# A change to a kernel

A Trainium2 kernel in raw Bass. Each change is traced through the code before it is run; then its result is given, and at the end why.

## The reference

~~~python
import numpy as np
import jax
import jax.numpy as jnp
def _softmax(x, axis=-1):
    return jax.nn.softmax(x, axis=axis)
def _gelu(x):
    return jax.nn.gelu(x, approximate=True)
def _silu(x):
    return jax.nn.silu(x)
def _sigmoid(x):
    return jax.nn.sigmoid(x)
def _layernorm(x, axis=-1, eps=1e-05):
    m = jnp.mean(x, axis=axis, keepdims=True)
    v = jnp.var(x, axis=axis, keepdims=True)
    return (x - m) / jnp.sqrt(v + eps)
def _scatter_add(tgt, idx, src, axis=0):
    return tgt.at[idx].add(src)
def _segment_sum(src, seg, n):
    return jax.ops.segment_sum(src, seg, n)
kernel_name = 'mk_adj_preln_d1_adj_r2_ef0f2d'
def setup_inputs(seed: int=0):
    np.random.seed(seed)
    _w = jnp.asarray
    def _rec_inputs():
        import jax
        import jax.numpy as jnp
        _gk = jax.random.key(seed)
        x = -0.0005207 + 1.001 * jax.random.normal(jax.random.fold_in(_gk, 1), (8192, 128), jnp.float32)
        _w = (1.0 + jnp.arange(8192, dtype=jnp.float32)) ** (-0.5)
        _w = _w / _w.mean()
        _pij = jnp.clip(0.000244141 * _w[:, None] * _w[None, :], 0.0, 1.0)
        _a = jax.random.uniform(jax.random.fold_in(_gk, 2), (8192, 8192)) < _pij
        _a = jnp.logical_or(_a, jnp.eye(8192, dtype=bool))
        _af = _a.astype(jnp.float32)
        _af = _af * jax.random.uniform(jax.random.fold_in(_gk, 3), (8192, 8192), jnp.float32, 0.05, 1)
        adj = _af
        return (x, adj)
    x, adj = _rec_inputs()
    def _L0_gnn_setup():
        import jax, jax.numpy as jnp
        import numpy as np
        ALPHA = 0.1
        N, F = (8192, 128)
        key = jax.random.key(seed)
        k1, k2, k3 = jax.random.split(key, 3)
        x = jax.random.normal(k1, (N, F), dtype=jnp.float32)
        adj = jax.random.uniform(k2, (N, N), dtype=jnp.float32)
        h = jax.random.normal(k3, (N, F), dtype=jnp.float32)
        return {'x': x, 'adj': adj, 'h': h}
    _L0_gnn_all = _L0_gnn_setup()
    _L0_gnn_in = {k: v for k, v in _L0_gnn_all.items() if k in ('h',)}
    del _L0_gnn_all
    return {'x': x, 'adj': adj, 'L0_gnn_h': _L0_gnn_in['h']}
def reference(x, adj, L0_gnn_h):
    import jax
    import jax.numpy as jnp
    def _L0_gnn_ref(x, adj, h):
        import jax, jax.numpy as jnp
        import numpy as np
        ALPHA = 0.1
        N, F = (8192, 128)
        return (1.0 - ALPHA) * (adj @ x) + ALPHA * h
    h = jnp.maximum(_layernorm(x, axis=-1), 0.0)
    x = x + _L0_gnn_ref(h, adj, L0_gnn_h)
    return x
_drawn_inputs = setup_inputs
def setup_inputs(seed=0):
    import zlib
    import numpy as np
    out = dict(_drawn_inputs(seed))
    spreads = {}
    factors = {}
    for name, (base, spread) in spreads.items():
        noise = np.random.default_rng([zlib.crc32(name.encode()), seed]).standard_normal(out[name].shape)
        drawn = base * np.exp(spread * noise) if base else spread * noise
        out[name] = jnp.asarray(drawn.astype(out[name].dtype))
    for name, factor in factors.items():
        out[name] = (out[name] * factor).astype(out[name].dtype)
    return out
~~~

## The kernel

This version passes the check below.

~~~python
from contextlib import ExitStack
import concourse.bass as bass
from concourse import mybir
F32 = mybir.dt.float32
F32R = mybir.dt.float32r
ALU = mybir.AluOpType
ACT = mybir.ActivationFunctionType
ALPHA = 0.1
EPS = 1e-05
P = 128
BM = 512
TILES_U = 4
TILES_G = 8
WIDE = 3
RING = 8
X_RING = 4
PLAIN = (0, 4, 8, 12, 19, 32, 33, 34, 38, 42, 49, 53, 57)
SPLIT = tuple(k for k in range(64) if k not in PLAIN)
CHUNKS = len(SPLIT) // WIDE
PLAIN_AHEAD = (1, 1, 1, 1, 0, 1, 1, 1, 0, 1, 1, 1, 0, 1, 1, 1, 0)
FIRST = 11
COPIED = (2, 4, 6, 8, 10, 12, 14)
EARLY_AT = (0, 6, 12, 19, 27, 0, 7, 13)
EARLY = 31
BASE_AT = (11, 13)
SLOTS = 2
PARTS = 3
ROWS = 3
HALF = 4096.0
BELOW = 1.0 - 2.0 ** -13
def first_tile(c):
    return SPLIT[c * WIDE]
def plains_ahead(c):
    return range(sum(PLAIN_AHEAD[:c]), sum(PLAIN_AHEAD[:c + 1]))
def last_chunk(u):
    return max(min(c for c in range(CHUNKS) if k in SPLIT[c * WIDE:(c + 1) * WIDE] or
                   k in [PLAIN[p] for n in range(c + 1) for p in plains_ahead(n)])
               for k in range(u * TILES_U, (u + 1) * TILES_U))
def gnn_layer(nc, adj_t, x_t, h_t, out_t):
    GROUPS, F = x_t.shape[0], x_t.shape[1]
    BLOCKS, UNITS = adj_t.shape[0], adj_t.shape[1]
    KT = GROUPS * TILES_G
    BT = BM // P
    LAPS = UNITS // RING
    N_SPLIT = len(SPLIT)
    SPLIT_AT = [sum(k < g * TILES_G for k in SPLIT) for g in range(GROUPS + 1)]
    PLAIN_FIRST = first_tile(FIRST)
    assert F == P and UNITS * TILES_U == KT == len(PLAIN) + N_SPLIT and BLOCKS * BT == KT and UNITS % RING == 0
    assert TILES_G == 2 * TILES_U == 2 * BT and BLOCKS % 2 == 0 and N_SPLIT == CHUNKS * WIDE
    assert all(first_tile(c) + 2 == SPLIT[c * WIDE + 2] for c in range(CHUNKS)) and sum(PLAIN_AHEAD) == len(PLAIN)
    assert all(first_tile(c) // (RING * TILES_U) == (first_tile(c) + 2) // (RING * TILES_U) for c in range(CHUNKS))
    def chunk(i, c):
        return (i - 1) * CHUNKS + (CHUNKS - FIRST + c)
    def slot(odd, c):
        return (c + odd + FIRST) % SLOTS
    def reused(i, c, slots=SLOTS):
        return not (isinstance(i, int) and i == 0 and c < FIRST + slots)
    def a1_free(i, c):
        if c >= PARTS:
            return chunk(i, c) - PARTS + 1
        return chunk(i, c) - min(c - n for n in range(c - CHUNKS, 0) if (n + CHUNKS) % PARTS == c % PARTS) + 1
    def copies(i, c):
        before = sum(n < c for n in COPIED)
        late = sum(n >= FIRST for n in COPIED)
        if isinstance(i, int) and i == 0:
            return before - (len(COPIED) - late)
        return late + (i - 1) * len(COPIED) + before
    def unit_landed(i, u):
        return i * (16 * LAPS) + 16 * (u // RING + 1)
    with ExitStack() as ctx:
        def sb(name, shape, dt=F32):
            return ctx.enter_context(nc.sbuf_tensor(name, shape, dt))
        def sem(name):
            return ctx.enter_context(nc.semaphore(name))
        room = sb("room", [P, X_RING * TILES_G // BT, BM])
        plain_h = sb("plain_h", [P, len(PLAIN), F])
        h1_sb = sb("h1_sb", [P, N_SPLIT, F], F32R)
        h2_sb = sb("h2_sb", [P, N_SPLIT, F], F32R)
        e_sb = sb("e_sb", [P, N_SPLIT, F], F32R)
        adj_sb = sb("adj_sb", [P, RING * TILES_U, BM])
        early_h = sb("early_h", [P, EARLY, F])
        a1_sb = sb("a1_sb", [P, PARTS, WIDE, BM], F32R)
        a2_sb = sb("a2_sb", [P, SLOTS, WIDE, BM], F32R)
        d_sb = sb("d_sb", [P, SLOTS, WIDE, BM], F32R)
        touch = sb("touch", [P, BT])
        identity = sb("identity", [P, P])
        stats = sb("stats", [P, TILES_G, 6])
        mean2 = sb("mean2", [P, TILES_G])
        shift = sb("shift", [P, 2, TILES_G])
        gap = sb("gap", [P, TILES_G])
        gap2 = sb("gap2", [P, TILES_G])
        spread = sb("spread", [P, TILES_G])
        within = sb("within", [P, TILES_G])
        var = sb("var", [P, TILES_G])
        std = sb("std", [P, TILES_G])
        rough = sb("rough", [P, TILES_G])
        square = sb("square", [P, TILES_G])
        error = sb("error", [P, TILES_G])
        rstd = sb("rstd", [P, 2, TILES_G])
        large = ctx.enter_context(nc.psum_tensor("large", [P, BM], F32))
        small = ctx.enter_context(nc.psum_tensor("small", [P, BM], F32))
        lead = ctx.enter_context(nc.psum_tensor("lead", [P, SLOTS * WIDE, BM], F32R))
        def rows(g, k):
            return lead[:, (g + 1) % ROWS * 2 + k // BT, k % BT * F:(k % BT + 1) * F].bitcast(F32)
        base_sb, xrow_sb, out_sb = room[:, 0, :], room[:, 1, :], room[:, 2, :]
        def x_tile(g, k):
            return room[:, g % X_RING * 2 + k // BT, k % BT * P:(k % BT + 1) * P]
        def unsplit(k):
            if k in PLAIN:
                return plain_h[:, PLAIN.index(k), :]
            g = k // TILES_G
            return early_h[:, EARLY_AT[g] + SPLIT.index(k) - SPLIT_AT[g], :]
        def group_of(part, g):
            return part[:, SPLIT_AT[g]:SPLIT_AT[g + 1], :]
        def unsplit_of(g):
            return early_h[:, EARLY_AT[g]:EARLY_AT[g] + SPLIT_AT[g + 1] - SPLIT_AT[g], :]
        def adj_of(c, t0=0, t1=WIDE):
            at = first_tile(c) % (RING * TILES_U)
            return adj_sb[:, at + t0:at + t1, :]
        def lead_of(s, t0=0, t1=WIDE):
            return lead[:, s * WIDE + t0:s * WIDE + t1, :]
        begin_loaded = sem("begin_loaded")
        x_loaded = [sem(f"x_loaded{g}") for g in range(GROUPS)]
        adj_loaded = [sem(f"adj_loaded{j}") for j in range(RING)]
        rows_ready = sem("rows_ready")
        cleared = sem("cleared")
        identity_ready = sem("identity_ready")
        base_loaded = sem("base_loaded")
        unit_used = sem("unit_used")
        ln_step = sem("ln_step")
        stats_ready = sem("stats_ready")
        var_ready = sem("var_ready")
        std_ready = sem("std_ready")
        rstd_ready = sem("rstd_ready")
        scale_ready = sem("scale_ready")
        h_ready = sem("h_ready")
        h1_ready = sem("h1_ready")
        e_ready = sem("e_ready")
        h_split = sem("h_split")
        lead_ready = sem("lead_ready")
        a1_ready = sem("a1_ready")
        a1_copied = sem("a1_copied")
        a1_used = sem("a1_used")
        a2_dve = sem("a2_dve")
        a2_pool = sem("a2_pool")
        a2_used = sem("a2_used")
        d_ready = sem("d_ready")
        d_used = sem("d_used")
        base_scaled = sem("base_scaled")
        base_summed = sem("base_summed")
        large_taken = sem("large_taken")
        out_ready = sem("out_ready")
        stored = sem("stored")
        block = ctx.enter_context(nc.Block())
        @block.sync
        def _(sp):
            def load_x(g):
                if g >= X_RING:
                    sp.wait_ge(rows_ready, (g - X_RING + 1) * (TILES_G // BT))
                at = g % X_RING * 2
                sp.dma_start(room[:, at:at + 2, :], x_t[g]).then_inc(x_loaded[g], 16)
            def load_unit(i, u):
                at = u % RING * TILES_U
                sp.dma_start(adj_sb[:, at:at + TILES_U, :], adj_t[i, u]).then_inc(adj_loaded[u % RING], 16)
            def load_base(i, group, half):
                sp.dma_start(base_sb, h_t[i]).then_inc(base_loaded, 16)
                sp.dma_start(xrow_sb, x_t[group, :, half * BM:(half + 1) * BM]).then_inc(base_loaded, 16)
            def wait_for_room(i, u):
                j, v = (i, u - RING) if u >= RING else (i - 1, u + UNITS - RING)
                if isinstance(j, int) and j == 0 and (v + 1) * TILES_U <= PLAIN_FIRST:
                    sp.wait_ge(unit_used, v + 1)
                else:
                    sp.wait_ge(a2_used, chunk(j, last_chunk(v)) + 1)
            def store(i):
                sp.wait_ge(out_ready, i)
                sp.dma_start(out_t[i - 1], out_sb).then_inc(stored, 16)
            sp.dma_start(room[:, 0, :], x_t[0, :, 0:BM]).then_inc(begin_loaded, 16)
            sp.dma_start(room[:, 1, :], x_t[0, :, BM:2 * BM]).then_inc(x_loaded[0], 16)
            for u in range(UNITS):
                if u >= RING:
                    wait_for_room(0, u)
                load_unit(0, u)
                if u + 1 < GROUPS:
                    load_x(u + 1)
            sp.wait_ge(rows_ready, GROUPS * (TILES_G // BT))
            load_base(0, 0, 0)
            def load_block_unit(i, u, group, half):
                wait_for_room(i, u)
                load_unit(i, u)
                if u == RING + 4:
                    store(i)
                    load_base(i, group, half)
            for u in range(UNITS):
                load_block_unit(1, u, 0, 1)
            with sp.Fori(1, BLOCKS // 2) as pair:
                for u in range(UNITS):
                    load_block_unit(pair * 2, u, pair, 0)
                for u in range(UNITS):
                    load_block_unit(pair * 2 + 1, u, pair, 1)
            store(BLOCKS)
            sp.wait_ge(stored, 16 * (BLOCKS + 1))
        @block.gpsimd
        def _(pool):
            nc.gpsimd.memset(identity[:, :], 0.0).then_inc(cleared, 1)
            pool.wait_ge(cleared, 1)
            nc.gpsimd.affine_select(out=identity[:, :], in_=identity[:, :], compare_op=ALU.not_equal, fill=1.0,
                                    base=0, pattern=[[-1, P]], channel_multiplier=1).then_inc(identity_ready, 1)
            def scaled_cross_h(g):
                pool.wait_ge(e_ready, g + 1)
                part = group_of(e_sb, g)
                nc.gpsimd.tensor_scalar(part, part.bitcast(F32), HALF, 1.0, ALU.mult, ALU.mult).then_inc(h_split, 1)
            def trailing_parts(i, odd, c):
                s, n = slot(odd, c), chunk(i, c)
                base_at = BASE_AT[isinstance(i, int) and i == 0]
                if c == base_at:
                    pool.wait_ge(base_loaded, i * 32 + 32)
                pool.wait_ge(a1_ready, n + 1)
                if reused(i, c):
                    pool.wait_ge(a2_used, n - SLOTS + 1)
                nc.gpsimd.tensor_tensor(a2_sb[:, s, 1:WIDE, :], adj_of(c, 1),
                                        a1_sb[:, c % PARTS, 1:WIDE, :].bitcast(F32), ALU.subtract).then_inc(a2_pool, 1)
                if c == base_at:
                    nc.gpsimd.tensor_scalar(base_sb, base_sb, ALPHA, 1.0,
                                            ALU.mult, ALU.mult).then_inc(base_scaled, 1)
                if c == base_at + 1:
                    pool.wait_ge(base_scaled, i + 1)
                    nc.gpsimd.tensor_tensor(base_sb, base_sb, xrow_sb,
                                            ALU.add).then_inc(base_summed, 1)
            def whole_block(i, odd):
                for c in range(CHUNKS):
                    trailing_parts(i, odd, c)
            for g in range(GROUPS):
                scaled_cross_h(g)
            for c in range(FIRST, CHUNKS):
                trailing_parts(0, 0, c)
            with pool.Fori(0, BLOCKS // 2 - 1) as pair:
                whole_block(pair * 2 + 1, 1)
                whole_block(pair * 2 + 2, 0)
            whole_block(BLOCKS - 1, 1)
        @block.tensor
        def _(pe):
            def turn(g):
                pe.wait_ge(begin_loaded if g == 0 else x_loaded[g], 16)
                if g >= ROWS:
                    pe.wait_ge(h_ready, (g - ROWS + 1) * TILES_G)
                for k in range(TILES_G):
                    if g == 0 and k == TILES_G // 2:
                        pe.wait_ge(x_loaded[0], 16)
                    mm = nc.tensor.transpose(rows(g, k), x_tile(g, k), identity[:, :])
                    if k % BT == BT - 1:
                        mm.then_inc(rows_ready, 1)
            def early_products(k0, k1):
                for k in range(k0, k1):
                    pe.wait_ge(h_ready, k + 1)
                    mm = nc.tensor.matmul(large[:, :], unsplit(k), adj_sb[:, k % (RING * TILES_U), :],
                                          start=(k == 0), stop=False)
                    if k % TILES_U == TILES_U - 1:
                        mm.then_inc(unit_used, 1)
            def plain_product(i, p):
                k = PLAIN[p]
                pe.wait_ge(adj_loaded[k // TILES_U % RING], unit_landed(i, k // TILES_U))
                nc.tensor.matmul(large[:, :], plain_h[:, p, :], adj_sb[:, k % (RING * TILES_U), :],
                                 start=(p == 0), stop=False)
            def cross_products(i, odd, c):
                pe.wait_ge(d_ready, chunk(i, c) + 1)
                for t in range(WIDE):
                    mm = nc.tensor.matmul(large[:, :], e_sb[:, c * WIDE + t, :], d_sb[:, slot(odd, c), t, :],
                                          start=False, stop=(c == CHUNKS - 1 and t == WIDE - 1))
                mm.then_inc(d_used, 1)
            def leading_products(i, odd, c, first):
                pe.wait_ge(a1_ready, chunk(i, c) + 1)
                for t in (1, 2, 0):
                    if t == 0 and c in COPIED:
                        pe.wait_ge(a1_copied, copies(i, c) + 1)
                    mm = nc.tensor.matmul(small[:, :], h1_sb[:, c * WIDE + t, :], a1_sb[:, c % PARTS, t, :],
                                          start=(first and t == 1), stop=False)
                mm.then_inc(a1_used, 1)
            def trailing_products(i, odd, c):
                pe.wait_ge(a2_dve, chunk(i, c) + 1)
                pe.wait_ge(a2_pool, chunk(i, c) + 1)
                for t in range(WIDE):
                    mm = nc.tensor.matmul(small[:, :], h2_sb[:, c * WIDE + t, :], a2_sb[:, slot(odd, c), t, :],
                                          start=False, stop=(c == CHUNKS - 1 and t == WIDE - 1))
                mm.then_inc(a2_used, 1)
            def warm(count):
                for _ in range(count):
                    nc.tensor.matmul(small[:, 0:P], identity[:, :], identity[:, :], start=True, stop=True)
            def whole_block(i, odd):
                for c in range(CHUNKS):
                    if c == 0:
                        pe.wait_ge(large_taken, i)
                    for p in plains_ahead(c):
                        plain_product(i, p)
                    cross_products(i, odd, c)
                    if c == 0:
                        pe.wait_ge(out_ready, i)
                    leading_products(i, odd, c, c == 0)
                    trailing_products(i, odd, c)
            pe.wait_ge(identity_ready, 1)
            warm(4)
            turn(0)
            warm(10)
            pe.wait_ge(adj_loaded[0], 16)
            early_products(0, TILES_U // 2)
            turn(1)
            early_products(TILES_U // 2, TILES_U)
            turn(2)
            for u in range(1, (PLAIN_FIRST + TILES_U - 1) // TILES_U):
                pe.wait_ge(adj_loaded[u % RING], 16 * (u // RING + 1))
                early_products(u * TILES_U, min((u + 1) * TILES_U, PLAIN_FIRST))
                if u + 2 < GROUPS:
                    turn(u + 2)
            for c in range(FIRST, CHUNKS):
                g = SPLIT[c * WIDE + WIDE - 1] // TILES_G
                if c == FIRST or g != SPLIT[c * WIDE - 1] // TILES_G:
                    pe.wait_ge(h_split, g + 1)
                for p in plains_ahead(c):
                    if PLAIN[p] >= PLAIN_FIRST:
                        plain_product(0, p)
                cross_products(0, 0, c)
                leading_products(0, 0, c, c == FIRST)
                trailing_products(0, 0, c)
            with pe.Fori(0, BLOCKS // 2 - 1) as pair:
                whole_block(pair * 2 + 1, 1)
                whole_block(pair * 2 + 2, 0)
            whole_block(BLOCKS - 1, 1)
        @block.scalar
        def _(act):
            act.dma_start(touch[:, :], adj_t[0, 0, :, 0, 0:BT]).then_inc(stored, 16)
            def deviation(n, k0=0, k1=TILES_G):
                act.wait_ge(var_ready, n + 1)
                nc.scalar.activation(std[:, k0:k1], var[:, k0:k1], ACT.Sqrt).then_inc(std_ready, 1)
            def normalise(g, k0, k1):
                for k in range(k0, k1):
                    nc.scalar.activation(unsplit(g * TILES_G + k), rows(g, k), ACT.Relu,
                                         scale=rstd[:, g % 2, k:k + 1],
                                         bias=shift[:, g % 2, k:k + 1]).then_inc(h_ready, 1)
            def leading_h(g):
                act.wait_ge(h_ready, g * TILES_G + TILES_G)
                nc.scalar.activation(group_of(h1_sb, g), unsplit_of(g), ACT.Copy,
                                     scale=BELOW / HALF).then_inc(h1_ready, 1)
            deviation(0, 0, BT)
            act.wait_ge(scale_ready, 1)
            normalise(0, 0, BT)
            deviation(1, BT, TILES_G)
            act.wait_ge(scale_ready, 2)
            normalise(0, BT, TILES_G)
            deviation(2)
            leading_h(0)
            for g in range(1, GROUPS):
                if EARLY_AT[g] < EARLY_AT[g - 1] or g > GROUPS - 3:
                    act.wait_ge(unit_used, (g - 4 + 1) * 2)
                act.wait_ge(scale_ready, g + 2)
                normalise(g, 0, TILES_G - 2)
                if g < GROUPS - 1:
                    deviation(g + 2)
                normalise(g, TILES_G - 2, TILES_G)
                leading_h(g)
            def leading_part(i, odd, c):
                s, n = slot(odd, c), chunk(i, c)
                u0, u1 = first_tile(c) // TILES_U, (first_tile(c) + WIDE - 1) // TILES_U
                act.wait_ge(adj_loaded[u0 % RING], unit_landed(i, u0))
                if u1 > u0:
                    act.wait_ge(adj_loaded[u1 % RING], unit_landed(i, u1))
                if reused(i, c):
                    act.wait_ge(a2_dve, n - SLOTS + 1)
                nc.scalar.activation(lead_of(s), adj_of(c), ACT.Copy, scale=BELOW).then_inc(lead_ready, 1)
                if reused(i, c, PARTS):
                    act.wait_ge(a1_used, a1_free(i, c))
                    act.wait_ge(a2_pool, a1_free(i, c))
                t0 = 1 if c in COPIED else 0
                nc.scalar.activation(a1_sb[:, c % PARTS, t0:WIDE, :], adj_of(c, t0), ACT.Copy,
                                     scale=BELOW).then_inc(a1_ready, 1)
            def whole_block(i, odd):
                for c in range(CHUNKS):
                    leading_part(i, odd, c)
            for c in range(FIRST, CHUNKS):
                if c == FIRST:
                    act.wait_ge(h_ready, KT)
                leading_part(0, 0, c)
            with act.Fori(0, BLOCKS // 2 - 1) as pair:
                whole_block(pair * 2 + 1, 1)
                whole_block(pair * 2 + 2, 0)
            whole_block(BLOCKS - 1, 1)
        @block.vector
        def _(dve):
            STEPS = 5
            def statistics(g, k):
                if k % BT == 0:
                    dve.wait_ge(rows_ready, g * (TILES_G // BT) + (k // BT + 1))
                done = nc.vector.bn_stats(stats[:, k, :], rows(g, k))
                if k == TILES_G - 1 or (g == 0 and k == BT - 1):
                    done.then_inc(stats_ready, 1)
            def sums(n, k0=0, k1=TILES_G):
                s = stats[:, k0:k1, :]
                dve.wait_ge(stats_ready, n + 1)
                nc.vector.tensor_tensor(gap[:, k0:k1], s[:, :, 1], s[:, :, 4], ALU.subtract)
                nc.vector.tensor_tensor(spread[:, k0:k1], s[:, :, 2], s[:, :, 5], ALU.add)
                nc.vector.tensor_tensor(mean2[:, k0:k1], s[:, :, 1], s[:, :, 4], ALU.add).then_inc(ln_step, 1)
            def variance(n, k0=0, k1=TILES_G):
                dve.wait_ge(ln_step, n * STEPS + 1)
                nc.vector.tensor_scalar(within[:, k0:k1], spread[:, k0:k1], 1.0 / F, EPS, ALU.mult, ALU.add)
                nc.vector.scalar_tensor_tensor(gap2[:, k0:k1], gap[:, k0:k1], 0.25, gap[:, k0:k1],
                                               ALU.mult, ALU.mult).then_inc(ln_step, 1)
                dve.wait_ge(ln_step, n * STEPS + 2)
                nc.vector.tensor_tensor(var[:, k0:k1], within[:, k0:k1], gap2[:, k0:k1],
                                        ALU.add).then_inc(var_ready, 1)
            def inverse(g, n, k0=0, k1=TILES_G):
                ahead = 1 <= g < GROUPS - 1
                dve.wait_ge(std_ready, n + 1)
                nc.vector.reciprocal(rough[:, k0:k1], std[:, k0:k1]).then_inc(ln_step, 1)
                if ahead:
                    for k in range(BT):
                        statistics(g + 1, k)
                dve.wait_ge(ln_step, n * STEPS + 3)
                nc.vector.tensor_tensor(square[:, k0:k1], rough[:, k0:k1], rough[:, k0:k1],
                                        ALU.mult).then_inc(ln_step, 1)
                if ahead:
                    statistics(g + 1, BT)
                dve.wait_ge(ln_step, n * STEPS + 4)
                nc.vector.scalar_tensor_tensor(error[:, k0:k1], square[:, k0:k1], -0.5, var[:, k0:k1],
                                               ALU.mult, ALU.mult).then_inc(ln_step, 1)
                if ahead:
                    statistics(g + 1, BT + 1)
                dve.wait_ge(ln_step, n * STEPS + 5)
                if g >= 2:
                    dve.wait_ge(h_ready, (g - 1) * TILES_G)
                nc.vector.scalar_tensor_tensor(rstd[:, g % 2, k0:k1], error[:, k0:k1], 1.5, rough[:, k0:k1],
                                               ALU.add, ALU.mult).then_inc(rstd_ready, 1)
                if ahead:
                    statistics(g + 1, BT + 2)
                dve.wait_ge(rstd_ready, n + 1)
                nc.vector.scalar_tensor_tensor(shift[:, g % 2, k0:k1], mean2[:, k0:k1], -0.5,
                                               rstd[:, g % 2, k0:k1], ALU.mult, ALU.mult).then_inc(scale_ready, 1)
                if ahead:
                    statistics(g + 1, BT + 3)
            def trailing_h(g):
                dve.wait_ge(h1_ready, g + 1)
                nc.vector.scalar_tensor_tensor(group_of(h2_sb, g), group_of(h1_sb, g).bitcast(F32), -HALF,
                                               unsplit_of(g), ALU.mult, ALU.add)
            def cross_h(g):
                nc.vector.scalar_tensor_tensor(group_of(e_sb, g), group_of(h1_sb, g).bitcast(F32), -(HALF + 1.0),
                                               unsplit_of(g), ALU.mult, ALU.add).then_inc(e_ready, 1)
            def add_large(i):
                dve.wait_ge(base_summed, i)
                dve.wait_ge(d_used, chunk(i, 0))
                nc.vector.scalar_tensor_tensor(base_sb, large[:, :], 1.0 - ALPHA, base_sb,
                                               ALU.mult, ALU.add).then_inc(large_taken, 1)
            def add_small(i):
                dve.wait_ge(large_taken, i)
                dve.wait_ge(a2_used, chunk(i, 0))
                dve.wait_ge(stored, i * 16)
                nc.vector.scalar_tensor_tensor(out_sb, small[:, :], (1.0 - ALPHA) * (HALF + 1.0), base_sb,
                                               ALU.mult, ALU.add).then_inc(out_ready, 1)
            def trailing_parts(i, odd, c, between=None):
                s, n = slot(odd, c), chunk(i, c)
                dve.wait_ge(lead_ready, n + 1)
                if reused(i, c):
                    dve.wait_ge(d_used, n - SLOTS + 1)
                nc.vector.scalar_tensor_tensor(d_sb[:, s, :, :], lead_of(s).bitcast(F32), 1.0 + 1.0 / HALF, adj_of(c),
                                               ALU.mult, ALU.subtract).then_inc(d_ready, 1)
                if between is not None:
                    between(i)
                if c in COPIED:
                    if reused(i, c, PARTS):
                        dve.wait_ge(a1_used, a1_free(i, c))
                    nc.vector.tensor_copy(a1_sb[:, c % PARTS, 0:1, :], lead_of(s, 0, 1).bitcast(F32)).then_inc(a1_copied, 1)
                if reused(i, c):
                    dve.wait_ge(a2_used, n - SLOTS + 1)
                nc.vector.tensor_tensor(a2_sb[:, s, 0:1, :], adj_of(c, 0, 1), lead_of(s, 0, 1).bitcast(F32),
                                        ALU.subtract).then_inc(a2_dve, 1)
            def whole_block(i, odd):
                for c in range(CHUNKS):
                    trailing_parts(i, odd, c, add_large if c == 0 else None)
                    if c == 0:
                        add_small(i)
            for k in range(BT):
                statistics(0, k)
            sums(0, 0, BT)
            variance(0, 0, BT)
            statistics(0, BT)
            inverse(0, 0, 0, BT)
            for k in range(BT + 1, TILES_G):
                statistics(0, k)
            sums(1, BT, TILES_G)
            variance(1, BT, TILES_G)
            inverse(0, 1, BT, TILES_G)
            for k in range(TILES_G):
                statistics(1, k)
            sums(2)
            variance(2)
            for g in range(1, GROUPS):
                inverse(g, g + 1)
                if g < GROUPS - 1:
                    sums(g + 2)
                trailing_h(g - 1)
                if g < GROUPS - 1:
                    variance(g + 2)
                cross_h(g - 1)
            trailing_h(GROUPS - 1)
            cross_h(GROUPS - 1)
            for c in range(FIRST, CHUNKS):
                trailing_parts(0, 0, c)
            with dve.Fori(0, BLOCKS // 2 - 1) as pair:
                whole_block(pair * 2 + 1, 1)
                whole_block(pair * 2 + 2, 0)
            whole_block(BLOCKS - 1, 1)
            add_large(BLOCKS)
            add_small(BLOCKS)
def kernel(x, adj, L0_gnn_h):
    import numpy as np
    import concourse.bacc as bacc
    from concourse.bass_utils import run_bass_kernel_spmd
    x, adj, h = (np.asarray(a) for a in (x, adj, L0_gnn_h))
    N, F = x.shape
    blocks, units = N // BM, N // (P * TILES_U)
    def transposed(a, rows):
        return np.ascontiguousarray(a.reshape(-1, rows, F).transpose(0, 2, 1))
    arrays = {
        "adj_t": np.ascontiguousarray(adj.reshape(blocks, BM, units, TILES_U, P).transpose(0, 2, 4, 3, 1)),
        "x_t": transposed(x, TILES_G * P),
        "h_t": transposed(h, BM),
    }
    nc = bacc.Bacc("TRN2", target_bir_lowering=False, num_devices=1,
                   dynamic_dma_scratch_size=1024)
    args = [nc.dram_tensor(name, a.shape, F32, kind="ExternalInput").ap() for name, a in arrays.items()]
    out = nc.dram_tensor("out_t", (blocks, F, BM), F32, kind="ExternalOutput").ap()
    gnn_layer(nc, *args, out)
    r = run_bass_kernel_spmd(nc, [arrays], core_ids=[0])
    return np.ascontiguousarray(r.results[0]["out_t"].transpose(0, 2, 1).reshape(N, F))
~~~

## The check

Each version is built for the chip and then run in the instruction-level simulator with its race detector on. The run must end, and the outputs must be finite and agree with the reference within bounds. A version can fail by a data race, a semaphore race, a deadlock, NaN or inf, wrong values, a read of memory that it has not written, or a refusal by the build. The simulator fills memory that was never written with NaN and refuses most reads of bytes that still belong to an earlier tile. The race detector takes semaphore waits and drains, with what follows from them, as order. Queue order serves between TensorE's matmuls and transposes, except in the row-tile case below; on another engine it does not order a compute instruction's write after an earlier compute instruction's read, whatever the distance. It also counts as data races, when nothing orders them, two engines on one PSUM bank and 32-partition quadrant, reads included; two matmuls from different row tiles of one tiling mode into one bank and quadrant; and two Pool instructions in which different Q7 cores both read or both write the same 16 partitions, the cores being counted from each operand's start partition. A wait on an engine's compute instruction covers its earlier compute instructions. Most reads of SBUF or PSUM bytes last written under another tensor's name are refused, padding included.

## Change 1, to the kernel above

~~~diff
--- before.py
+++ after.py
@@ -14,26 +14,33 @@
 WIDE = 3
 RING = 8
 X_RING = 4
-PLAIN = (0, 4, 8, 12, 19, 32, 33, 34, 38, 42, 49, 53, 57)
+PLAIN = (0, 1, 11, 15, 21, 31, 35, 42, 46, 50, 54)
+RUNS = ((2, 3), (5, 3), (8, 3), (12, 3), (16, 2), (18, 3), (22, 3), (25, 3), (28, 3), (32, 3), (36, 3), (39, 3), (43, 3), (47, 3), (51, 3), (55, 3), (58, 3), (61, 3))
+PLAIN_AHEAD = (2, 0, 0, 1, 1, 0, 1, 0, 0, 1, 1, 0, 1, 1, 1, 1, 0, 0)
 SPLIT = tuple(k for k in range(64) if k not in PLAIN)
-CHUNKS = len(SPLIT) // WIDE
-PLAIN_AHEAD = (1, 1, 1, 1, 0, 1, 1, 1, 0, 1, 1, 1, 0, 1, 1, 1, 0)
-FIRST = 11
-COPIED = (2, 4, 6, 8, 10, 12, 14)
-EARLY_AT = (0, 6, 12, 19, 27, 0, 7, 13)
-EARLY = 31
-BASE_AT = (11, 13)
+CHUNKS = len(RUNS)
+FIRST = 12
+COPIED = (4, 6, 8, 10, 12, 14, 16)
+WHOLE = (4,)
+EARLY_AT = (0, 6, 12, 19, 0, 7, 13, 19)
+EARLY_FREE = (0, 0, 0, 0, 4, 6, 6, 8)
+EARLY = 27
+BASE_AT = (12, 15)
 SLOTS = 2
 PARTS = 3
 ROWS = 3
 HALF = 4096.0
 BELOW = 1.0 - 2.0 ** -13
 def first_tile(c):
-    return SPLIT[c * WIDE]
+    return RUNS[c][0]
+def width(c):
+    return RUNS[c][1]
+def split_tile(c):
+    return sum(width(n) for n in range(c))
 def plains_ahead(c):
     return range(sum(PLAIN_AHEAD[:c]), sum(PLAIN_AHEAD[:c + 1]))
 def last_chunk(u):
-    return max(min(c for c in range(CHUNKS) if k in SPLIT[c * WIDE:(c + 1) * WIDE] or
+    return max(min(c for c in range(CHUNKS) if first_tile(c) <= k < first_tile(c) + width(c) or
                    k in [PLAIN[p] for n in range(c + 1) for p in plains_ahead(n)])
                for k in range(u * TILES_U, (u + 1) * TILES_U))
 def gnn_layer(nc, adj_t, x_t, h_t, out_t):
@@ -46,25 +53,20 @@
     SPLIT_AT = [sum(k < g * TILES_G for k in SPLIT) for g in range(GROUPS + 1)]
     PLAIN_FIRST = first_tile(FIRST)
     assert F == P and UNITS * TILES_U == KT == len(PLAIN) + N_SPLIT and BLOCKS * BT == KT and UNITS % RING == 0
-    assert TILES_G == 2 * TILES_U == 2 * BT and BLOCKS % 2 == 0 and N_SPLIT == CHUNKS * WIDE
-    assert all(first_tile(c) + 2 == SPLIT[c * WIDE + 2] for c in range(CHUNKS)) and sum(PLAIN_AHEAD) == len(PLAIN)
-    assert all(first_tile(c) // (RING * TILES_U) == (first_tile(c) + 2) // (RING * TILES_U) for c in range(CHUNKS))
+    assert TILES_G == 2 * TILES_U == 2 * BT and CHUNKS % SLOTS == CHUNKS % PARTS == 0
+    assert SPLIT == tuple(k for c in range(CHUNKS) for k in range(first_tile(c), first_tile(c) + width(c)))
+    assert all(first_tile(c) // (RING * TILES_U) == (first_tile(c) + width(c) - 1) // (RING * TILES_U)
+               for c in range(CHUNKS)) and sum(PLAIN_AHEAD) == len(PLAIN)
     def chunk(i, c):
         return (i - 1) * CHUNKS + (CHUNKS - FIRST + c)
-    def slot(odd, c):
-        return (c + odd + FIRST) % SLOTS
     def reused(i, c, slots=SLOTS):
         return not (isinstance(i, int) and i == 0 and c < FIRST + slots)
-    def a1_free(i, c):
-        if c >= PARTS:
-            return chunk(i, c) - PARTS + 1
-        return chunk(i, c) - min(c - n for n in range(c - CHUNKS, 0) if (n + CHUNKS) % PARTS == c % PARTS) + 1
+    def halves(i, c):
+        wide, late = CHUNKS - len(WHOLE), sum(n not in WHOLE for n in range(FIRST, CHUNKS))
+        return (i - 1) * wide + (late + sum(n not in WHOLE for n in range(c)))
     def copies(i, c):
-        before = sum(n < c for n in COPIED)
         late = sum(n >= FIRST for n in COPIED)
-        if isinstance(i, int) and i == 0:
-            return before - (len(COPIED) - late)
-        return late + (i - 1) * len(COPIED) + before
+        return (i - 1) * len(COPIED) + (late + sum(n < c for n in COPIED))
     def unit_landed(i, u):
         return i * (16 * LAPS) + 16 * (u // RING + 1)
     with ExitStack() as ctx:
@@ -114,11 +116,12 @@
             return part[:, SPLIT_AT[g]:SPLIT_AT[g + 1], :]
         def unsplit_of(g):
             return early_h[:, EARLY_AT[g]:EARLY_AT[g] + SPLIT_AT[g + 1] - SPLIT_AT[g], :]
-        def adj_of(c, t0=0, t1=WIDE):
+        def adj_of(c, t0=0, t1=None):
             at = first_tile(c) % (RING * TILES_U)
-            return adj_sb[:, at + t0:at + t1, :]
-        def lead_of(s, t0=0, t1=WIDE):
-            return lead[:, s * WIDE + t0:s * WIDE + t1, :]
+            return adj_sb[:, at + t0:at + (width(c) if t1 is None else t1), :]
+        def lead_of(c, t0=0, t1=None):
+            at = c % SLOTS * WIDE
+            return lead[:, at + t0:at + (width(c) if t1 is None else t1), :]
         begin_loaded = sem("begin_loaded")
         x_loaded = [sem(f"x_loaded{g}") for g in range(GROUPS)]
         adj_loaded = [sem(f"adj_loaded{j}") for j in range(RING)]
@@ -209,16 +212,19 @@
                 pool.wait_ge(e_ready, g + 1)
                 part = group_of(e_sb, g)
                 nc.gpsimd.tensor_scalar(part, part.bitcast(F32), HALF, 1.0, ALU.mult, ALU.mult).then_inc(h_split, 1)
-            def trailing_parts(i, odd, c):
-                s, n = slot(odd, c), chunk(i, c)
+            def trailing_parts(i, c):
+                n, t0, t1 = chunk(i, c), 0 if c in WHOLE else 1, width(c)
                 base_at = BASE_AT[isinstance(i, int) and i == 0]
                 if c == base_at:
                     pool.wait_ge(base_loaded, i * 32 + 32)
                 pool.wait_ge(a1_ready, n + 1)
+                if c in WHOLE and c in COPIED:
+                    pool.wait_ge(a1_copied, copies(i, c) + 1)
                 if reused(i, c):
                     pool.wait_ge(a2_used, n - SLOTS + 1)
-                nc.gpsimd.tensor_tensor(a2_sb[:, s, 1:WIDE, :], adj_of(c, 1),
-                                        a1_sb[:, c % PARTS, 1:WIDE, :].bitcast(F32), ALU.subtract).then_inc(a2_pool, 1)
+                nc.gpsimd.tensor_tensor(a2_sb[:, c % SLOTS, t0:t1, :], adj_of(c, t0),
+                                        a1_sb[:, c % PARTS, t0:t1, :].bitcast(F32),
+                                        ALU.subtract).then_inc(a2_pool, 1)
                 if c == base_at:
                     nc.gpsimd.tensor_scalar(base_sb, base_sb, ALPHA, 1.0,
                                             ALU.mult, ALU.mult).then_inc(base_scaled, 1)
@@ -226,17 +232,13 @@
                     pool.wait_ge(base_scaled, i + 1)
                     nc.gpsimd.tensor_tensor(base_sb, base_sb, xrow_sb,
                                             ALU.add).then_inc(base_summed, 1)
-            def whole_block(i, odd):
-                for c in range(CHUNKS):
-                    trailing_parts(i, odd, c)
             for g in range(GROUPS):
                 scaled_cross_h(g)
             for c in range(FIRST, CHUNKS):
-                trailing_parts(0, 0, c)
-            with pool.Fori(0, BLOCKS // 2 - 1) as pair:
-                whole_block(pair * 2 + 1, 1)
-                whole_block(pair * 2 + 2, 0)
-            whole_block(BLOCKS - 1, 1)
+                trailing_parts(0, c)
+            with pool.Fori(1, BLOCKS) as i:
+                for c in range(CHUNKS):
+                    trailing_parts(i, c)
         @block.tensor
         def _(pe):
             def turn(g):
@@ -261,41 +263,31 @@
                 pe.wait_ge(adj_loaded[k // TILES_U % RING], unit_landed(i, k // TILES_U))
                 nc.tensor.matmul(large[:, :], plain_h[:, p, :], adj_sb[:, k % (RING * TILES_U), :],
                                  start=(p == 0), stop=False)
-            def cross_products(i, odd, c):
+            def cross_products(i, c):
                 pe.wait_ge(d_ready, chunk(i, c) + 1)
-                for t in range(WIDE):
-                    mm = nc.tensor.matmul(large[:, :], e_sb[:, c * WIDE + t, :], d_sb[:, slot(odd, c), t, :],
-                                          start=False, stop=(c == CHUNKS - 1 and t == WIDE - 1))
+                for t in range(width(c)):
+                    mm = nc.tensor.matmul(large[:, :], e_sb[:, split_tile(c) + t, :], d_sb[:, c % SLOTS, t, :],
+                                          start=False, stop=(c == CHUNKS - 1 and t == width(c) - 1))
                 mm.then_inc(d_used, 1)
-            def leading_products(i, odd, c, first):
+            def leading_products(i, c, first):
                 pe.wait_ge(a1_ready, chunk(i, c) + 1)
-                for t in (1, 2, 0):
+                for t in reversed(range(width(c))):
                     if t == 0 and c in COPIED:
                         pe.wait_ge(a1_copied, copies(i, c) + 1)
-                    mm = nc.tensor.matmul(small[:, :], h1_sb[:, c * WIDE + t, :], a1_sb[:, c % PARTS, t, :],
-                                          start=(first and t == 1), stop=False)
+                    mm = nc.tensor.matmul(small[:, :], h1_sb[:, split_tile(c) + t, :], a1_sb[:, c % PARTS, t, :],
+                                          start=(first and t == width(c) - 1), stop=False)
                 mm.then_inc(a1_used, 1)
-            def trailing_products(i, odd, c):
-                pe.wait_ge(a2_dve, chunk(i, c) + 1)
+            def trailing_products(i, c):
+                if c not in WHOLE:
+                    pe.wait_ge(a2_dve, halves(i, c) + 1)
                 pe.wait_ge(a2_pool, chunk(i, c) + 1)
-                for t in range(WIDE):
-                    mm = nc.tensor.matmul(small[:, :], h2_sb[:, c * WIDE + t, :], a2_sb[:, slot(odd, c), t, :],
-                                          start=False, stop=(c == CHUNKS - 1 and t == WIDE - 1))
+                for t in range(width(c)):
+                    mm = nc.tensor.matmul(small[:, :], h2_sb[:, split_tile(c) + t, :], a2_sb[:, c % SLOTS, t, :],
+                                          start=False, stop=(c == CHUNKS - 1 and t == width(c) - 1))
                 mm.then_inc(a2_used, 1)
             def warm(count):
                 for _ in range(count):
                     nc.tensor.matmul(small[:, 0:P], identity[:, :], identity[:, :], start=True, stop=True)
-            def whole_block(i, odd):
-                for c in range(CHUNKS):
-                    if c == 0:
-                        pe.wait_ge(large_taken, i)
-                    for p in plains_ahead(c):
-                        plain_product(i, p)
-                    cross_products(i, odd, c)
-                    if c == 0:
-                        pe.wait_ge(out_ready, i)
-                    leading_products(i, odd, c, c == 0)
-                    trailing_products(i, odd, c)
             pe.wait_ge(identity_ready, 1)
             warm(4)
             turn(0)
@@ -311,19 +303,26 @@
                 if u + 2 < GROUPS:
                     turn(u + 2)
             for c in range(FIRST, CHUNKS):
-                g = SPLIT[c * WIDE + WIDE - 1] // TILES_G
-                if c == FIRST or g != SPLIT[c * WIDE - 1] // TILES_G:
+                g = (first_tile(c) + width(c) - 1) // TILES_G
+                if c == FIRST or g != (first_tile(c - 1) + width(c - 1) - 1) // TILES_G:
                     pe.wait_ge(h_split, g + 1)
                 for p in plains_ahead(c):
                     if PLAIN[p] >= PLAIN_FIRST:
                         plain_product(0, p)
-                cross_products(0, 0, c)
-                leading_products(0, 0, c, c == FIRST)
-                trailing_products(0, 0, c)
-            with pe.Fori(0, BLOCKS // 2 - 1) as pair:
-                whole_block(pair * 2 + 1, 1)
-                whole_block(pair * 2 + 2, 0)
-            whole_block(BLOCKS - 1, 1)
+                cross_products(0, c)
+                leading_products(0, c, c == FIRST)
+                trailing_products(0, c)
+            with pe.Fori(1, BLOCKS) as i:
+                for c in range(CHUNKS):
+                    if c == 0:
+                        pe.wait_ge(large_taken, i)
+                    for p in plains_ahead(c):
+                        plain_product(i, p)
+                    cross_products(i, c)
+                    if c == 0:
+                        pe.wait_ge(out_ready, i)
+                    leading_products(i, c, c == 0)
+                    trailing_products(i, c)
         @block.scalar
         def _(act):
             act.dma_start(touch[:, :], adj_t[0, 0, :, 0, 0:BT]).then_inc(stored, 16)
@@ -348,40 +347,43 @@
             deviation(2)
             leading_h(0)
             for g in range(1, GROUPS):
-                if EARLY_AT[g] < EARLY_AT[g - 1] or g > GROUPS - 3:
-                    act.wait_ge(unit_used, (g - 4 + 1) * 2)
+                if EARLY_FREE[g]:
+                    act.wait_ge(unit_used, EARLY_FREE[g])
                 act.wait_ge(scale_ready, g + 2)
                 normalise(g, 0, TILES_G - 2)
                 if g < GROUPS - 1:
                     deviation(g + 2)
                 normalise(g, TILES_G - 2, TILES_G)
                 leading_h(g)
-            def leading_part(i, odd, c):
-                s, n = slot(odd, c), chunk(i, c)
-                u0, u1 = first_tile(c) // TILES_U, (first_tile(c) + WIDE - 1) // TILES_U
+            def leading_part(i, c):
+                n, w = chunk(i, c), width(c)
+                u0, u1 = first_tile(c) // TILES_U, (first_tile(c) + w - 1) // TILES_U
                 act.wait_ge(adj_loaded[u0 % RING], unit_landed(i, u0))
                 if u1 > u0:
                     act.wait_ge(adj_loaded[u1 % RING], unit_landed(i, u1))
                 if reused(i, c):
-                    act.wait_ge(a2_dve, n - SLOTS + 1)
-                nc.scalar.activation(lead_of(s), adj_of(c), ACT.Copy, scale=BELOW).then_inc(lead_ready, 1)
+                    if (c - SLOTS) % CHUNKS in WHOLE:
+                        act.wait_ge(d_ready, n - SLOTS + 1)
+                        if (c - SLOTS) % CHUNKS in COPIED:
+                            act.wait_ge(a1_copied, copies(i, c - SLOTS) + 1)
+                    elif c >= SLOTS:
+                        act.wait_ge(a2_dve, halves(i, c - SLOTS) + 1)
+                    else:
+                        act.wait_ge(a2_dve, halves(i - 1, c - SLOTS + CHUNKS) + 1)
+                nc.scalar.activation(lead_of(c), adj_of(c), ACT.Copy, scale=BELOW).then_inc(lead_ready, 1)
                 if reused(i, c, PARTS):
-                    act.wait_ge(a1_used, a1_free(i, c))
-                    act.wait_ge(a2_pool, a1_free(i, c))
+                    act.wait_ge(a1_used, n - PARTS + 1)
+                    act.wait_ge(a2_pool, n - PARTS + 1)
                 t0 = 1 if c in COPIED else 0
-                nc.scalar.activation(a1_sb[:, c % PARTS, t0:WIDE, :], adj_of(c, t0), ACT.Copy,
+                nc.scalar.activation(a1_sb[:, c % PARTS, t0:w, :], adj_of(c, t0), ACT.Copy,
                                      scale=BELOW).then_inc(a1_ready, 1)
-            def whole_block(i, odd):
-                for c in range(CHUNKS):
-                    leading_part(i, odd, c)
             for c in range(FIRST, CHUNKS):
                 if c == FIRST:
                     act.wait_ge(h_ready, KT)
-                leading_part(0, 0, c)
-            with act.Fori(0, BLOCKS // 2 - 1) as pair:
-                whole_block(pair * 2 + 1, 1)
-                whole_block(pair * 2 + 2, 0)
-            whole_block(BLOCKS - 1, 1)
+                leading_part(0, c)
+            with act.Fori(1, BLOCKS) as i:
+                for c in range(CHUNKS):
+                    leading_part(i, c)
         @block.vector
         def _(dve):
             STEPS = 5
@@ -452,28 +454,26 @@
                 dve.wait_ge(stored, i * 16)
                 nc.vector.scalar_tensor_tensor(out_sb, small[:, :], (1.0 - ALPHA) * (HALF + 1.0), base_sb,
                                                ALU.mult, ALU.add).then_inc(out_ready, 1)
-            def trailing_parts(i, odd, c, between=None):
-                s, n = slot(odd, c), chunk(i, c)
+            def trailing_parts(i, c, between=None):
+                n = chunk(i, c)
                 dve.wait_ge(lead_ready, n + 1)
                 if reused(i, c):
                     dve.wait_ge(d_used, n - SLOTS + 1)
-                nc.vector.scalar_tensor_tensor(d_sb[:, s, :, :], lead_of(s).bitcast(F32), 1.0 + 1.0 / HALF, adj_of(c),
+                nc.vector.scalar_tensor_tensor(d_sb[:, c % SLOTS, 0:width(c), :], lead_of(c).bitcast(F32),
+                                               1.0 + 1.0 / HALF, adj_of(c),
                                                ALU.mult, ALU.subtract).then_inc(d_ready, 1)
                 if between is not None:
                     between(i)
                 if c in COPIED:
                     if reused(i, c, PARTS):
-                        dve.wait_ge(a1_used, a1_free(i, c))
-                    nc.vector.tensor_copy(a1_sb[:, c % PARTS, 0:1, :], lead_of(s, 0, 1).bitcast(F32)).then_inc(a1_copied, 1)
-                if reused(i, c):
-                    dve.wait_ge(a2_used, n - SLOTS + 1)
-                nc.vector.tensor_tensor(a2_sb[:, s, 0:1, :], adj_of(c, 0, 1), lead_of(s, 0, 1).bitcast(F32),
-                                        ALU.subtract).then_inc(a2_dve, 1)
-            def whole_block(i, odd):
-                for c in range(CHUNKS):
-                    trailing_parts(i, odd, c, add_large if c == 0 else None)
-                    if c == 0:
-                        add_small(i)
+                        dve.wait_ge(a1_used, n - PARTS + 1)
+                    nc.vector.tensor_copy(a1_sb[:, c % PARTS, 0:1, :],
+                                          lead_of(c, 0, 1).bitcast(F32)).then_inc(a1_copied, 1)
+                if c not in WHOLE:
+                    if reused(i, c):
+                        dve.wait_ge(a2_used, n - SLOTS + 1)
+                    nc.vector.tensor_tensor(a2_sb[:, c % SLOTS, 0:1, :], adj_of(c, 0, 1),
+                                            lead_of(c, 0, 1).bitcast(F32), ALU.subtract).then_inc(a2_dve, 1)
             for k in range(BT):
                 statistics(0, k)
             sums(0, 0, BT)
@@ -500,11 +500,12 @@
             trailing_h(GROUPS - 1)
             cross_h(GROUPS - 1)
             for c in range(FIRST, CHUNKS):
-                trailing_parts(0, 0, c)
-            with dve.Fori(0, BLOCKS // 2 - 1) as pair:
-                whole_block(pair * 2 + 1, 1)
-                whole_block(pair * 2 + 2, 0)
-            whole_block(BLOCKS - 1, 1)
+                trailing_parts(0, c)
+            with dve.Fori(1, BLOCKS) as i:
+                for c in range(CHUNKS):
+                    trailing_parts(i, c, add_large if c == 0 else None)
+                    if c == 0:
+                        add_small(i)
             add_large(BLOCKS)
             add_small(BLOCKS)
 def kernel(x, adj, L0_gnn_h):
~~~

### Trace

1. Hunks in order.
- Constants: PLAIN has 11 tiles, RUNS has 18 (start, width) pairs, FIRST is 12. COPIED, WHOLE, EARLY_AT, EARLY_FREE, EARLY=27 and BASE_AT are new or changed.
- Helpers: `first_tile`, `width`, `split_tile`, `last_chunk`; `chunk`, `halves`, `copies`; `slot` and `a1_free` go; `adj_of` and `lead_of` take widths.
- Pool: chunk 4 writes all of its a2 slot and waits on `a1_copied`; one loop over i.
- PE: widths, reversed leading order, no `a2_dve` wait for chunk 4.
- ACT: EARLY_FREE waits on `unit_used`; new wait before the `lead` write; a1 waits become n-PARTS+1.
- DVE: no a2 write for chunk 4; one loop over i.

2. Tiling. The runs are 2-4, 5-7, 8-10, 12-14, 16-17, 18-20, 22-24, 25-27, 28-30, 32-34, 36-38, 39-41, 43-45, 47-49, 51-53, 55-57, 58-60, 61-63. The gaps are 0, 1, 11, 15, 21, 31, 35, 42, 46, 50, 54, which is PLAIN. 17*3+2=53, and 53+11=64. PLAIN_AHEAD sums to 11. No run crosses tile 32. 18 divides by 2 and by 3, so the asserts hold and `c % SLOTS` and `c % PARTS` continue across blocks.

3. Space in bytes per partition. room 16384, plain_h 5632, h1/h2/e 81408, adj 65536, early_h 13824, a1 18432, a2 and d 24576, the small ones 1168: total 226960. The changes are -1024, +3072 and -2048, net zero. 229376 less the kernel's 1024 scratch is 228352. It fits. PSUM is still 1+1+6 banks.

4. Counters. chunk(0,12)=-18+6+12=0, chunk(1,0)=6, chunk(15,17)=275. copies: late is 3 (12, 14, 16), copies(0,12)=-7+3+4=0, copies(1,4)=3. halves: wide 17, late 6, halves(0,12)=-17+6+11=0, halves(1,0)=6. DVE increments `a2_dve` 6 times in block 0, then 17 per block. In block 1, chunks 0-3 bring it to 10 and chunk 5 to 11; halves(1,5)+1=11. All agree.

5. Is early_h overwritten too early? Split counts per group are 6, 6, 7, 7, 7, 6, 6, 8, so the slots are 0-5, 6-11, 12-18, 19-25, then 0-6, 7-12, 13-18, 19-26. Group 4 overlays groups 0 and 1: `unit_used` 4 means tiles 0-15 are consumed. Group 5 overlays group 1 and slot 12 (tile 16): `unit_used` 6 covers tiles 0-23. Group 6 overlays group 2, also 6. Group 7 overlays group 3, 8 covers tiles 0-31. The DVE readers: `act.wait_ge(scale_ready, g + 2)` for g=4 comes from inverse(4), after cross_h(2). For g=5 it comes after cross_h(3), for g=7 after cross_h(5). ACT's own leading_h read is ordered through `h1_ready`, trailing_h and `scale_ready`. Closed.

6. Can those waits deadlock? Tile 15 is consumed at u=3, after turn(4), which needs h_ready 16. Tile 23 is consumed at u=5, after turn(5) (h_ready 24) and turn(6) (h_ready 32, group 3). None needs group 5. inverse(6) reads rows of group 7; turn(7) needs h_ready 40, group 4, which needs only `unit_used` 4. Tile 31 needs h_ready 32. Units 8-15 load on `unit_used` 1-8. No cycle.

7. Block 0 handover. PLAIN_FIRST is 43 and range(1, 11) ends with tiles 40-42. `unit_used` reaches 10 at tile 39. For v=9, 40<=43 uses `unit_used` 10. For v=10 the wait is a2_used >= chunk(0,12)+1 = 1, after tiles 40-42 in PE order and chunk 12. At c=12, p=7 is tile 42, skipped as already multiplied. Tiles 46, 50 and 54 follow at c=13, 14, 15. h_split waits are 6, 7, 8 at c=12, 13, 15, covering the groups of 45, 49 and 57. Tile 46 is in group 5, and 50 and 54 are in group 6, ready by 7.

8. Ring reuse of adj_sb. last_chunk of units 2, 3, 5, 7, 8, 10, 12, 13 is 3, 4, 6, 9, 10, 12, 14, 15, including the late plain tiles. `a2_used` of chunk 4 follows PE's waits on `d_ready`, `a1_ready` and `a2_pool`, so the DVE, ACT and Pool reads of adj are all over. Chunk 11 (39-41) waits on units 9 and 10. Every `adj_loaded` wait precedes the load that would increment past it.

9. Chunk 4, lead. It has width 2, in lead banks 0-1. DVE reads it for d, then `tensor_copy` to a1 tile 0. Could ACT at chunk 6 write over a read in flight? It waits on `d_ready` n-1 and `a1_copied` copies(i,4)+1, which cover both reads. Other chunks end their reads with a2_dve. For c=0 and 1 the wait is halves(i-1, c+16)+1: i=1, c=0 gives -17+6+15+1=5, and chunk 16 of block 0 is the fifth. The intermediate (i-2)*17 is negative at i=1; the final value is positive. The Trainium skill does not say how such an expression is lowered; ordinary wrapping arithmetic gives the right result.

10. Chunk 4, a1 and a2. Slot 1 of a1: ACT writes tile 1, DVE tile 0; Pool waits on `a1_ready` and `a1_copied`, so both are written. Is Pool's tile 0 read overwritten? Slot 1 comes next at chunk 7, not COPIED, where ACT waits on `a1_used` and `a2_pool` n-2, which is chunk 4. DVE's copy at chunk 10 waits for chunk 7's leading products, after that. All COPIED are even, so c-3 is never copied and DVE's write to tile 0 follows `a1_used` of c-3. In a2 slot 0, tile 0 passes from DVE (chunk 2) to Pool (4) to DVE (6). Pool waits a2_used n-1, DVE at 6 likewise. The value is adj minus the copy of lead, the same subtraction as before.

11. PE on widths. Chunk 4 runs t=1, 0 and waits `a1_copied` before t=0. Chunks 0 and 12 have width 3, so start falls on t=2, the first issued; stop falls on chunk 17, t=2. split_tile(5)=14, and tile 18 has 14 split tiles before it (18 less 0, 1, 11, 15). The weights match. Unwritten third tiles of chunk 4 are never read.

12. Rows against lead. Groups 5, 6 and 7 used banks 0-1, 2-3 and 4-5. Chunk 12 writes banks 0-2 after h_ready 64; DVE's statistics precede `scale_ready`. Closed.

13. Base and store. In block 0 base is scaled at c=15 and summed at 16; later at 12 and 13. SP reloads at u=12 after a2_used of chunk 5 and out_ready i, and unit 12 is first needed at chunk 13. base_loaded i*32+32 is the full count. add_large(i) waits base_summed i, from the previous block. No cycle.

14. Loops. Fori(0, BLOCKS//2-1) plus a trailing block 15 covered i=1..15, so the end is exclusive, and Fori(1, 16) gives the same. SP still covers 1, then 2..15. Totals agree, and add_large(16) waits d_used chunk(16,0)=276, reached. In Fori `i` is no int, so `reused` is true and BASE_AT[0] is used.

15. Operands. Pool touches only SBUF, DVE reads one PSUM input per instruction, and each matmul fills one bank.

16. Weighing. No fault appeared. The riskiest new access is ACT's lead write at chunk 6 without an `a2_dve` wait, closed by `act.wait_ge(a1_copied, copies(i, c - SLOTS) + 1)` with the `d_ready` wait. A small residue lies in the negative intermediate of step 9. The forecast is a pass.

Verdict before the run: it passes the check (chance of passing: 90 in 100).

### Result

The version passed the check. It also gave the right result on a Trainium2 chip.

## Why change 1 passed

A near version failed with a data race:

~~~text
PsumBankConflict: PSUM bank conflict (core 0): Activation WRITE(lead) and the earlier DVE READ(lead) both use PSUM bank 2, partitions 0-31, and nothing orders them: the earlier instruction is DVE instruction #206 and engine Activation is only synchronized with DVE instructions through #205.
Prior Instruction I-1974 : DVE TensorCopy wait:S[a1_used]>=R[DVE_tmp_1947] out=[dt.float32r@a1_sb_set+1536:[[4608, 128], [1, 512]]] in=[dt.float32@lead_set:[[3072, 128], [1, 512]]]  update:S[a1_copied]++1
[cut]
~~~

From that version to this one:

~~~diff
--- before.py
+++ after.py
@@ -365,4 +365,6 @@
                     if (c - SLOTS) % CHUNKS in WHOLE:
                         act.wait_ge(d_ready, n - SLOTS + 1)
+                        if (c - SLOTS) % CHUNKS in COPIED:
+                            act.wait_ge(a1_copied, copies(i, c - SLOTS) + 1)
                     elif c >= SLOTS:
                         act.wait_ge(a2_dve, halves(i, c - SLOTS) + 1)
~~~

The weakest place is chunk 4, which is in both `WHOLE` and `COPIED`. In the kernel before the change, ACT waited on `a2_dve` before each reuse of `lead`. The DVE instruction behind that count stood after both other `lead` reads, so it covered them. Chunk 4 now has no DVE subtraction into a2. Its last `lead` read is the `tensor_copy` into `a1_sb`, after the instruction that raises `d_ready`.

At chunk 6 ACT writes the same banks. `act.wait_ge(a1_copied, copies(i, c - SLOTS) + 1)` covers the copy. The near version differs only in lacking this wait and its condition. Its message names a DVE TensorCopy raising `a1_copied`, and says Activation is synchronized only through DVE #205 while the copy is #206. Output offset 1536 is a1 slot 1 (3*512) and `lead` starts at its first bank, which fits chunk 4. That the ACT write is chunk 6 is likely, since its line is cut.

The deciding rule comes from the message: an ACT write and a DVE read of one PSUM bank and quadrant need an order. The Trainium skill's PSUM page says the same, calling an overlap a hardware error. The near version on a chip: not run.

The trace in hindsight. The forecast was right. Step 9 decided it: `d_ready` and `a1_copied` cover the two DVE reads of chunk 4. Step 1 is false in "chunk 4 writes all of its a2 slot": width is 2, so tiles 0 and 1 of three are written, as step 11 implies. Step 15 is false in "each matmul fills one bank": the `warm` products and the transposes write 128 of 512 columns. Neither affects the finding. Step 9 left open how the negative intermediate in `halves(i - 1, ...)` is lowered; the passing runs show no harm from it here. The counts of steps 2 to 8 recount correctly, the 226960 bytes among them.

To carry over. When one engine's last read of a PSUM slot is dropped for some chunks, list that engine's remaining reads of the slot and check that the next writer on another engine waits for the last of them, not merely the first.
